# A change to a kernel

A Trainium2 kernel in raw Bass. Each change is traced through the code before it is run; then its result is given, and at the end why.

## The inputs

From the reference program:

~~~python
kernel_name = 'mk_sandwich_d1_jaxref_r4_0c3b91'
_drawn_inputs = setup_inputs
def setup_inputs(seed: int=0):
    np.random.seed(seed)
    _w = jnp.asarray
    def _L0_attn_setup():
        import jax, jax.numpy as jnp
        import numpy as np
        D_MODEL = 256
        H = 16
        DH = D_MODEL // H
        WIN = 7
        PAD = WIN // 2
        B, L = (2, 1024)
        key = jax.random.key(seed)
        ks = jax.random.split(key, 12)
        s = lambda k, shape: jax.random.normal(k, shape, dtype=jnp.float32) * 0.02
        return {'x': jax.random.normal(ks[0], (B, L, D_MODEL), dtype=jnp.float32), 'wq': s(ks[1], (D_MODEL, D_MODEL)), 'wk': s(ks[2], (D_MODEL, D_MODEL)), 'wv': s(ks[3], (D_MODEL, D_MODEL)), 'wo': s(ks[4], (D_MODEL, D_MODEL)), 'bo': s(ks[5], (D_MODEL,)), 'cw1': s(ks[6], (H, 32, 1)), 'cb1': s(ks[7], (H, 32)), 'cw2': s(ks[8], (H, 32, 32)), 'cb2': s(ks[9], (H, 32)), 'cw3': s(ks[10], (H, 1, 32)), 'cb3': s(ks[11], (H, 1))}
    _L0_attn_in = _L0_attn_setup()
    def _L0_ffn_setup():
        import jax, jax.numpy as jnp
        import numpy as np
        B, T, D, H, E = (4, 512, 256, 512, 8)
        TOP_K = int(E * 0.25)
        key = jax.random.key(seed)
        ks = jax.random.split(key, 6)
        x = jax.random.normal(ks[0], (B, T, D), dtype=jnp.float32)
        gate = jax.random.normal(ks[1], (D, E), dtype=jnp.float32)
        W1 = jax.random.normal(ks[2], (E, D, H), dtype=jnp.float32) * D ** (-0.5)
        b1 = jnp.zeros((E, H), dtype=jnp.float32)
        W2 = jax.random.normal(ks[3], (E, H, D), dtype=jnp.float32) * H ** (-0.5)
        b2 = jnp.zeros((E, D), dtype=jnp.float32)
        return {'x': x, 'gate': gate, 'W1': W1, 'b1': b1, 'W2': W2, 'b2': b2}
    _L0_ffn_in = _L0_ffn_setup()
    _d = {'L0_attn_x': _L0_attn_in['x'], 'L0_attn_wq': _L0_attn_in['wq'], 'L0_attn_wk': _L0_attn_in['wk'], 'L0_attn_wv': _L0_attn_in['wv'], 'L0_attn_wo': _L0_attn_in['wo'], 'L0_attn_bo': _L0_attn_in['bo'], 'L0_attn_cw1': _L0_attn_in['cw1'], 'L0_attn_cb1': _L0_attn_in['cb1'], 'L0_attn_cw2': _L0_attn_in['cw2'], 'L0_attn_cb2': _L0_attn_in['cb2'], 'L0_attn_cw3': _L0_attn_in['cw3'], 'L0_attn_cb3': _L0_attn_in['cb3'], 'L0_ffn_gate': _L0_ffn_in['gate'], 'L0_ffn_W1': _L0_ffn_in['W1'], 'L0_ffn_b1': _L0_ffn_in['b1'], 'L0_ffn_W2': _L0_ffn_in['W2'], 'L0_ffn_b2': _L0_ffn_in['b2']}
    _x0 = _d['L0_attn_x']
    _d['L0_attn_x'] = jax.random.normal(jax.random.fold_in(jax.random.key(seed), 1), (4, 1024, 256), dtype=_x0.dtype)
    del _x0
    return _d
def setup_inputs(seed=0):
    import zlib
    import numpy as np
    out = dict(_drawn_inputs(seed))
    spreads = {'L0_ffn_b1': (0.0, 0.1), 'L0_ffn_b2': (0.0, 0.1)}
    factors = {'L0_attn_cw1': 26.175,
     'L0_attn_cb1': 64.0,
     'L0_attn_cw2': 21.86,
     'L0_attn_cb2': 53.43,
     'L0_attn_cw3': 23.31,
     'L0_attn_cb3': 8.0}
    for name, (base, spread) in spreads.items():
        noise = np.random.default_rng([zlib.crc32(name.encode()), seed]).standard_normal(out[name].shape)
        drawn = base * np.exp(spread * noise) if base else spread * noise
        out[name] = jnp.asarray(drawn.astype(out[name].dtype))
    for name, factor in factors.items():
        out[name] = (out[name] * factor).astype(out[name].dtype)
    return out
~~~

## The kernel

This version passes the check below. Parts that the changes do not touch are left out, as marked.

~~~python
from contextlib import ExitStack
import concourse.bass as bass
from concourse import mybir
F32 = mybir.dt.float32
F32R = mybir.dt.float32r
BF16 = mybir.dt.bfloat16
I32 = mybir.dt.int32
ALU = mybir.AluOpType
ACT = mybir.ActivationFunctionType
AX = mybir.AxisListType
P = 128
ds = bass.ds
def even_up(n):
    return n + n % 2
def need(eng, sem, count):
    if isinstance(count, int) and count <= 0:
        return
    eng.wait_ge(sem, count)
def run_steps(eng, n, stages, unroll=2, reuse=2):
    first = min(lag for lag, _ in stages)
    stages = [(lag - first, stage) for lag, stage in stages]
    most = max(lag for lag, _ in stages)
    def step(t, at, edge):
        for lag, stage in stages:
            if not edge or 0 <= t - lag < n:
                stage(t - lag, (at - lag) % unroll)
    start = -(-(most + reuse) // unroll) * unroll
    turns = max(0, (n - start) // unroll)
    if turns < 2:
        start, turns = n + most, 0
    for t in range(start):
        step(t, t % unroll, True)
    if turns:
        with eng.Fori(0, turns) as i:
            for at in range(unroll):
                step(unroll * i + (start + at), at, False)
        for t in range(start + unroll * turns, n + most):
            step(t, t % unroll, True)
def build(nc, x, wqkvT, woT, bo, cw1, cb1, cw2, cb2, cw3, cb3, gate, w1, b1, w2, b2, consts, out):
    B, L, D = x.shape
    N = B * L
    NT = N // P
    H = cw1.shape[0]
    DH = D // H
    J = cw1.shape[1]
    WIN = 7
    PAD = WIN // 2
    WH = WIN * H
    KC = D // P
    E, _, F = w1.shape
    FC = F // P
    TOPK = E // 4
    ROOM = N + P
    TILES = N * TOPK // P + E - 1
    SPARE = (E - 1) * P
    EW = KC * F
    assert EW == FC * D and N == P * NT and L % NT == 0
    SEQP = L // NT
    LN_EPS = 1e-5
    scale = float(DH) ** -0.5
    C = 2
    NU = NT // C
    GROUP = NT // 4
    PW = 6
    G = 2 * C
    CODED = 5
    RW = D + 2
    LATE = NT - PAD
    rows_in = nc.dram_tensor("rows_in", [E * ROOM + SPARE, RW], F32, kind="Internal").ap()
    rows_back = nc.dram_tensor("rows_back", [TOPK * N + (TILES + 1) * P, D], F32, kind="Internal").ap()
    with ExitStack() as top:
        def sem(name):
            return top.enter_context(nc.semaphore(name))
        def sb(ctx, name, shape, dt=F32):
            return ctx.enter_context(nc.sbuf_tensor(name, shape, dt))
        def psum(ctx, name, shape, dt=F32):
            return ctx.enter_context(nc.psum_tensor(name, shape, dt))
# ... lines 78 to 93 left out
        def apart(eng, *waits):
            waits = [(s, n if isinstance(n, int) else eng.to_reg(n)) for s, n in waits]
            eng.wait_ge(s_const, 16)
            for s, n in waits:
                need(eng, s, n)
# ... lines 99 to 102 left out
        Q = sb(ctx, "Q", [P, NT, RW])
        K = sb(ctx, "K", [P, (NT + 2 * PAD) * D])
        V = sb(ctx, "V", [P, (NT + 2 * PAD) * D])
# ... lines 106 to 136 left out
        def carve(rows, *shape):
            n = 1
            for m in shape:
                n *= m
            flat, at = lend
            lend[1] += n
            assert lend[1] <= flat.shape[1]
            v = flat[0:rows, at:at + n]
            return v if len(shape) == 1 else v.rearrange("p (a b) -> p a b", b=shape[1])
# ... lines 146 to 275 left out
        M = 4
# ... lines 277 to 288 left out
        def experts(eng, body):
            for part in range(2):
                body(0, part)
            with eng.Fori(1, E - 1) as e:
                for part in range(2):
                    body(e, part)
            for part in range(2):
                body(E - 1, part)
        def end_lists(eng, tail, lo, hi):
            for e in range(lo, hi):
                first = eng.value_load(tails[0:1, e:e + 1], min_val=0, max_val=E * ROOM - P)
                eng.dma_start(rows_in[ds(first, P), :], fill[:, :]).then_inc(tail, 16)
        def stage4_sp(sp):
            def load_w(e, part):
                if part == 0:
                    apart(sp, (s_prod, G * e + G), (s_wraw[0], 16 * e))
                else:
                    apart(sp, (s_wvp, G * e + G), (s_wvd, G * e + G))
                src, raw_w = parts[part][0:2]
                sp.dma_start(raw_w[:, ds(e * EW, EW)].rearrange("p (e c f) -> p e c f", e=1,
                                                                c=src.shape[2]),
                             src[:, ds(e, 1)]).then_inc(s_wlast if isinstance(e, int) and
                                                        e + part == E else s_wraw[part], 16)
# ... lines 312 to 325 left out
            def load_rows(j, k):
                need(sp, s_xgp, j - 3)
                need(sp, s_xid, j - 3)
                first = sp.value_load(jobs[0:1, 1, ds(j, 1)], min_val=0,
                                      max_val=E * ROOM + SPARE - P)
                sp.dma_start(xg[:, k, :], rows_in[ds(first, P), :]).then_inc(s_xg[k], 16)
            run_steps(sp, TILES, [(0, load_rows)], 4, 4)
            for k in range(4):
                sp.wait_ge(s_yst[k], 16 * ((TILES + 3 - k) // 4))
# ... lines 335 to 339 left out
            def store_out(q, k):
                sp.wait_ge(s_fin, q + 1)
                sp.dma_start(ov[:, ds(q * M * D, M * D)], fin[:, k, :]).then_inc(s_out[k], 16)
            run_steps(sp, NT // M, [(0, store_out)], 4, 4)
            for k in range(4):
                sp.wait_ge(s_out[k], 16 * NT // M // 4)
        def stage4_act(act):
            def rows_high(j, k):
                act.wait_ge(s_xgp, j + 1)
                need(act, s_h, j - 1)
                k = k % 2
                nc.scalar.copy(xgh[:, k, :, :], psT[k][:, 0:D].rearrange("p (c m) -> p c m", c=KC)) \
                  .then_inc(s_xgh, 1)
            def hidden_high(j, k):
                act.wait_ge(s_hTp, j + 1)
                need(act, s_y, j - 1)
                k = k % 2
                nc.scalar.copy(hTh[:, k, :, :], psB[k][:, :].rearrange("p (c m) -> p c m", c=FC)) \
                  .then_inc(s_hTh, 1)
            def relu(j, k):
                act.wait_ge(s_h, j + 1)
                need(act, s_hTp, j - 1)
                k = k % 2
                nc.scalar.activation(hr[:, k, :], psA[k][:, 0:F], ACT.Relu).then_inc(s_hr, 1)
            run_steps(act, TILES, [(0, rows_high), (2, hidden_high), (1, relu)], 4)
            def norm4(q, k):
                act.wait_ge(s_nm4, q + 1)
                need(act, s_fin, q - 1)
                for m in range(M):
                    mv = nc.scalar.activation(nrm[:, k % 2, m * D:(m + 1) * D],
                                              moe[:, k % 4, m * D:(m + 1) * D], ACT.Identity,
                                              bias=nm4[:, k % 2, m:m + 1],
                                              scale=rs4[:, k % 2, m:m + 1])
                mv.then_inc(s_nrm, 1)
            def weigh(q, k):
                act.wait_ge(s_yp[k], 32)
                need(act, s_nrm, q - 3)
                for m in range(M):
                    t = q * M + m
                    nc.scalar.activation(moe[:, k % 4, m * D:(m + 1) * D], yp[:, 0, ds(t * D, D)],
                                         ACT.Identity, scale=gates[:, 0, ds(t, 1)]).then_inc(s_o1, 1)
            run_steps(act, NT // M, [(0, weigh), (2, norm4)], 8)
        def finish_unit(eng, eng_, q, k):
            need(eng, s_out[k], 4 * (q - k))
            eng_.tensor_tensor(fin[:, k, :], nrm[:, k % 2, :], xs[:, ds(q * M * D, M * D)],
                               ALU.add).then_inc(s_fin, 1)
        def stage4_dve(v, weights_of):
            def weights(j, k):
                if isinstance(j, int) and j == 3:
                    weights_of()
            def rows_low(j, k):
                v.wait_ge(s_xgh, j + 1)
                k2 = k % 2
                nc.vector.tensor_tensor(xgl[:, k2, :, :].rearrange("p c m -> p (c m)"), psT[k2][:, 0:D],
                                        xgh[:, k2, :, :].bitcast(F32).rearrange("p c m -> p (c m)"),
                                        ALU.subtract).then_inc(s_xgl, 1)
# ... lines 396 to 410 left out
            def hidden_low(j, k):
                v.wait_ge(s_hTh, j + 1)
                k = k % 2
                nc.vector.tensor_tensor(hTl[:, k, :, :].rearrange("p c m -> p (c m)"), psB[k][:, :],
                                        hTh[:, k, :, :].bitcast(F32).rearrange("p c m -> p (c m)"),
                                        ALU.subtract).then_inc(s_hTl, 1)
            def copy_out(j, k):
                v.wait_ge(s_y, j + 1)
                need(v, s_yst[k], 4 * (j - k))
                nc.vector.tensor_copy(ysb[:, k, :], psC[k % 2][:, 0:D]).then_inc(s_ys, 1)
            run_steps(v, TILES, [(0, rows_low), (2, hidden_low), (3, copy_out), (1, number), (1, weights)],
                      4, 4)
            def combine(q, k):
# ... lines 424 to 437 left out
                for m in range(M):
                    nc.vector.bn_aggr(mv4[:, b, m, :], st4[:, b, m, :]).then_inc(s_mv4, 1)
            run_steps(v, NT // M, [(0, combine)], 8)
            for q in range(NT // M - 2, NT // M):
                v.wait_ge(s_nrm, q + 1)
                v.wait_ge(s_fin, q)
                finish_unit(v, nc.vector, q, q % 4)
        def stage5_pool(pool):
            def scatter_back(j, k):
                apart(pool, (s_xid, j + 1), (s_ys, j + 1))
                nc.gpsimd.indirect_dma_start(
                    rows_back, bass.IndirectOffsetOnAxis(ap=xid[:, k:k + 1], axis=0),
                    ysb[:, k, :], None).then_inc(s_yst[k], 16)
            run_steps(pool, TILES, [(0, scatter_back)], 4)
            def rstd4(q, k):
                pair = lambda a: a.to_broadcast([P, M])
# ... lines 454 to 468 left out
            def finish(q, k):
                if q < NT // M - 2:
                    pool.wait_ge(s_nrm, q + 1)
                    finish_unit(pool, nc.gpsimd, q, k)
            run_steps(pool, NT // M, [(0, rstd4), (1, finish)], 4, 4)
        def stage4_pe(pe):
            pe.wait_ge(s_jobs, 2)
            pe.wait_ge(s_wlo[0], NU)
            pe.wait_ge(s_wlo[1], E)
            pe.wait_ge(s_bias, 7)
            def turn_rows(j, k):
                pe.wait_ge(s_xg[k], 4 * (j - k) + 16)
                need(pe, s_xgl, j - 1)
                transposes(pe, xg[:, k, :], psT[k % 2], KC).then_inc(s_xgp, 1)
            codes = {}
            def load_code(j, k):
                if k == 0 and (not isinstance(j, int) or 2 <= j <= TILES - CODED + 2):
                    codes["turn"] = pe.value_load(jobs[0:1, 2, ds(j, 1)], min_val=0,
                                                  max_val=E ** CODED - 1)
                    codes["from"] = j
            def expert(j, at):
                if isinstance(j, int):
                    if "from" not in codes or not 0 <= j - codes["from"] + 2 < CODED:
                        return pe.value_load(jobs[0:1, 0, j:j + 1], min_val=0, max_val=E - 1)
                    at = j - codes["from"] + 2
                return (codes["turn"] >> (at * (E.bit_length() - 1))) & (E - 1)
            def product(pe, bank, e, xh, xl, wh, wl, chunks, n, bias_at, low_ready):
                nc.tensor.matmul(bank, sel[:, ds(e * P, P)], bias[:, bias_at:bias_at + n],
                                 start=True, stop=False)
                for c in range(chunks):
                    w = ds(e * EW + c * n, n)
                    nc.tensor.matmul(bank, xh[:, c, :], wl[:, w], start=False, stop=False)
                    nc.tensor.matmul(bank, xh[:, c, :], wh[:, w], start=False, stop=False)
                low_ready()
                for c in range(chunks):
                    mm = nc.tensor.matmul(bank, xl[:, c, :], wh[:, ds(e * EW + c * n, n)],
                                          start=False, stop=(c == chunks - 1))
                return mm
            def hidden(j, k):
                apart(pe, (s_hr, j - 1),
                      (s_xgh, j + 1))
                at, k = (k + 1) % 4 + 1, k % 2
                product(pe, psA[k][:, 0:F], expert(j, at), xgh[:, k], xgl[:, k], w1h, w1l, KC, F, 0,
                        lambda: apart(pe, (s_xgl, j + 1))) \
                    .then_inc(s_h, 1)
            def turn_hidden(j, k):
                pe.wait_ge(s_hr, j + 1)
                need(pe, s_hTl, j - 1)
                k = k % 2
                transposes(pe, hr[:, k, :], psB[k], FC).then_inc(s_hTp, 1)
            def outp(j, k):
                apart(pe, (s_ys, j - 1),
                      (s_hTh, j + 1))
                at, k = (k + 2) % 4, k % 2
                product(pe, psC[k][:, 0:D], expert(j, at), hTh[:, k], hTl[:, k], w2h, w2l, FC, D, F,
                        lambda: apart(pe, (s_hTl, j + 1))) \
                    .then_inc(s_y, 1)
            run_steps(pe, TILES, [(0, load_code), (0, turn_rows), (2, turn_hidden), (1, hidden), (2, outp)], 4, 4)
        def proj_step(w, c):
            r = w * C + c
            return (r + LATE) % NT if isinstance(w, int) else r - PAD
        def weighted(eng, on, u, c, lo, hi):
            eng.wait_ge(s_fw, u + 1)
            need(eng, s_ws, C * u + c - 1)
            n = (hi - lo) * H
            return on.tensor_tensor(
                wval[:, c, lo * D:hi * D].rearrange("p (a d) -> p a d", d=DH),
                fw[:, c, lo * H:hi * H].rearrange("p (a o) -> p a o", o=1).to_broadcast([P, n, DH]),
                V[:, ds((u * C + c + lo) * D, (hi - lo) * D)].rearrange("p (a d) -> p a d", d=DH),
                ALU.mult)
        w_h = lambda a: a.rearrange("p c (w h) -> p c w h", h=H)
        SMALL = 6 + 3
        def transposes(pe, src, dst, chunks):
            for c in range(chunks):
                mm = nc.tensor.transpose(dst[:, c * P:(c + 1) * P], src[:, c * P:(c + 1) * P], ident)
            return mm
        block = top.enter_context(nc.Block())
        @block.sync
        def _(sp):
            sp.dma_start(con[:, :], consts).then_inc(s_const, 16)
            for n in (3, 0, 1, 2):
                m = GROUP * D
                sp.dma_start(xs[:, n * m:(n + 1) * m], xv[:, n * m:(n + 1) * m]).then_inc(s_x[n], 16)
                if n == 3:
                    sp.dma_start(wqkv[:, :, :], wqkvT.rearrange("(c p) n -> p c n", p=P)) \
                      .then_inc(s_wq, 16)
            sp.dma_start(wo[:, :, :], woT.rearrange("(c p) n -> p c n", p=P)).then_inc(s_w, 16)
            sp.dma_start(gatew[:, :, :], gate.rearrange("(c p) n -> p c n", p=P)).then_inc(s_w, 16)
            sp.wait_ge(s_halo0, 4)
            sp.wait_ge(s_qkvs, 2)
            for T in (K, V):
                for b in range(B):
                    lo, hi = b * SEQP, (b + 1) * SEQP
                    sp.dma_start(T[lo + 1:hi, 0:PAD * D],
                                 T[lo:hi - 1, NT * D:(NT + PAD) * D]).then_inc(s_halo[0], 16)
            sp.wait_ge(s_qkvs, 3)
            for T in (K, V):
                for b in range(B):
                    lo, hi = b * SEQP, (b + 1) * SEQP
                    sp.dma_start(T[lo:hi - 1, (NT + PAD) * D:(NT + 2 * PAD) * D],
                                 T[lo + 1:hi, PAD * D:2 * PAD * D]).then_inc(s_halo[1], 16)
            sp.wait_ge(s_iota, 3)
            sp.wait_ge(s_zero, 1)
            for n in range(E - 1):
                sp.dma_start(rows_in[E * ROOM + n * P:E * ROOM + (n + 1) * P, :],
                             fill[:, :]).then_inc(s_spare, 16)
            stage4_sp(sp)
        @block.gpsimd
        def _(pool):
            number = dict(allow_small_or_imprecise_dtypes=True)
            nc.gpsimd.iota(past[:, :], [[P, TILES]], base=0, channel_multiplier=0,
                           **number).then_inc(s_iota, 1)
            nc.gpsimd.iota(Q[:, :, D], [[1, NT]], base=0, channel_multiplier=NT,
                           **number).then_inc(s_iota, 1)
            nc.gpsimd.iota(fill[:, D:D + 1], [[1, 1]], base=N, channel_multiplier=1,
                           **number).then_inc(s_iota, 1)
            pool.wait_ge(s_const, 16)
            for i, n in enumerate((3, 0, 1, 2)):
                r = slice(n * GROUP, (n + 1) * GROUP)
                pool.wait_ge(s_mom0, 7 * i + 7)
                nc.gpsimd.tensor_tensor(ln0[:, 1, r], ln1s[:, 4, r], halves.to_broadcast([P, GROUP]),
                                        ALU.pow).then_inc(s_rstd0, 1)
                pool.wait_ge(s_rstd0, i + 1)
                nc.gpsimd.tensor_tensor(ln0[:, 0, r], ln1s[:, 0, r], ln0[:, 1, r],
                                        ALU.mult).then_inc(s_nm0, 1)
            def rstd(m, u, used):
                var = lmv[m][:, :, 1]
                mean = lmv[m][:, :, 0]
                pair = lambda a: a.to_broadcast([P, C])
                pool.wait_ge(s_lmv[m], C * u + C)
                nc.gpsimd.tensor_tensor(lve[m][:, :], var, pair(epss), ALU.add).then_inc(s_lve[m], 1)
                need(pool, s_lnm[m], u)
                nc.gpsimd.tensor_tensor(lneg[m][:, :], mean, pair(minus),
                                        ALU.mult).then_inc(s_lneg[m], 1)
                pool.wait_ge(s_lve[m], u + 1)
                for sem_, n in used:
                    need(pool, sem_, n)
                nc.gpsimd.tensor_tensor(lrs[m][:, :], lve[m][:, :], pair(halves),
                                        ALU.pow).then_inc(s_lrs[m], 1)
                pool.wait_ge(s_lneg[m], u + 1)
                pool.wait_ge(s_lrs[m], u + 1)
                nc.gpsimd.tensor_tensor(lnm[m][:, :], lneg[m][:, :], lrs[m][:, :],
                                        ALU.mult).then_inc(s_lnm[m], 1)
            def rstd2(u, k):
                rstd(0, u, ((s_x1, C * u),))
            def rstd3(u, k):
                rstd(1, u, ((s_xn2, u),))
            def weigh_exp(u, k):
                pool.wait_ge(s_exp, u + 1)
                need(pool, s_zs, u)
                need(pool, s_fw, u)
                nc.gpsimd.tensor_tensor(ew[:, 1], ew[:, 0],
                                        conn[:, :].rearrange("p (o a) -> p o a", o=1)
                                        .to_broadcast([P, C, WH]), ALU.mult).then_inc(s_wt, 1)
            def values(u, k):
                if not (isinstance(u, int) and u < NU // 4):
                    pool.wait_ge(s_halo[1], 16 * 2 * B)
                for c in range(C):
                    weighted(pool, nc.gpsimd, u, c, 0, PW).then_inc(s_wvp, 1)
            def send(g, n, rows=xr):
                for i in range(G):
                    nc.gpsimd.indirect_dma_start(
                        rows_in, bass.IndirectOffsetOnAxis(ap=slots[:, g, n, i:i + 1], axis=0),
                        rows[:, i, :], None).then_inc(s_scat, 16)
            def scatter(u, k):
                if k % 2 == 1:
                    apart(pool, (s_slots, u + 1), (s_rows, u + 1))
                    send(k // 2, 0, xr_last if isinstance(u, int) and u == NU - 1 else xr)
                elif not (isinstance(u, int) and u == 0):
                    send((k // 2 + 1) % 2, 1)
            def low1(u, k):
                if k % 2 == 1 and not (isinstance(u, int) and u >= NU - 3):
                    low1_of(u)
            def low1_of(u):
                pool.wait_ge(s_whi[0], u + 1)
                at = ds((u - 1) * (EW // 2), EW)
                nc.gpsimd.tensor_tensor(w1l[:, at], w1r[:, at], w1h[:, at].bitcast(F32),
                                        ALU.subtract).then_inc(s_wlo[0], 2)
            pool.wait_ge(s_cn, 15)
            pool.wait_ge(s_halo[0], 16 * 2 * B)
            run_steps(pool, NU, [(8, rstd2), (12, low1), (6, weigh_exp), (8, rstd3), (6, values),
                                 (11, scatter)], 4)
            send((NU // 2 + 1) % 2, 1, xr_last)
            for u in (NU - 3, NU - 1):
                low1_of(u)
            stage5_pool(pool)
        @block.vector
        def _(v):
            nc.vector.memset(fill[:, 0:D], 0.0)
            nc.vector.memset(fill[:, D + 1:RW], 0.0).then_inc(s_zero, 1)
            nc.vector.memset(ones1[:, :], 1.0).then_inc(s_zero, 1)
            nc.vector.memset(ones3[:, :], 1.0).then_inc(s_zero, 1)
            nc.vector.memset(onesb[:, :], 1.0).then_inc(s_zero, 1)
            nc.vector.memset(gm[:, G:G + 1, :], 0.0).then_inc(s_zero, 1)
            for T in (K, V):
                nc.vector.memset(T[:, 0:PAD * D], 0.0).then_inc(s_halo0, 1)
                nc.vector.memset(T[:, (NT + PAD) * D:(NT + 2 * PAD) * D], 0.0).then_inc(s_halo0, 1)
            v.wait_ge(s_const, 16)
            nc.vector.tensor_copy(tri[:, :], con[:, P:2 * P]).then_inc(s_zero, 1)
            nc.vector.tensor_copy(base[:, :], ebase).then_inc(s_zero, 1)
            def ln1(i, n):
                r = slice(n * GROUP, (n + 1) * GROUP)
                v.wait_ge(s_x[n], 16)
                for t in range(n * GROUP, (n + 1) * GROUP):
                    nc.vector.bn_stats(st0[:, t:t + 1, :], xs[:, t * D:(t + 1) * D]) \
                      .then_inc(s_stat0, 1)
                v.wait_ge(s_stat0, GROUP * (i + 1))
                mean, dif, dsq, m2, var = (ln1s[:, a, r] for a in range(5))
                col = [st0[:, r, a] for a in range(6)]
                nc.vector.tensor_tensor(mean, col[1], col[4], ALU.add).then_inc(s_mom0, 1)
                nc.vector.tensor_tensor(dif, col[1], col[4], ALU.subtract).then_inc(s_mom0, 1)
                nc.vector.tensor_tensor(m2, col[2], col[5], ALU.add).then_inc(s_mom0, 1)
                v.wait_ge(s_mom0, 7 * i + 3)
                nc.vector.tensor_tensor(dsq, dif, dif, ALU.mult).then_inc(s_mom0, 1)
                nc.vector.tensor_scalar(m2, m2, 1.0 / D, LN_EPS, ALU.mult, ALU.add) \
                  .then_inc(s_mom0, 1)
                v.wait_ge(s_mom0, 7 * i + 5)
                nc.vector.scalar_tensor_tensor(var, dsq, 0.25, m2, ALU.mult, ALU.add) \
                  .then_inc(s_mom0, 1)
                nc.vector.tensor_scalar(mean, mean, -0.5, None, ALU.mult).then_inc(s_mom0, 1)
            for i, n in enumerate((3, 0, 1, 2)):
                ln1(i, n)
            def put(a):
                return nc.vector.tensor_copy(bo3[:, :, :], a.rearrange("p (o d) -> p o d", o=1)
                                             .to_broadcast([3, C, D]))
            v.wait_ge(s_small, 16 * SMALL)
            put(bo_raw).then_inc(s_bo, 1)
            v.wait_ge(s_bo, 1)
            nc.vector.scalar_tensor_tensor(bo_mid, bo3[:, 0, :], later(0), bo_raw, ALU.mult,
                                           ALU.add).then_inc(s_bo, 1)
            v.wait_ge(s_bo, 2)
            put(bo_mid).then_inc(s_bo, 1)
            v.wait_ge(s_bo, 3)
            nc.vector.scalar_tensor_tensor(bo_low, bo3[:, 0, :], later(1), bo_mid, ALU.mult,
                                           ALU.add).then_inc(s_bo, 1)
            v.wait_ge(s_bo, 4)
            put(bo_low).then_inc(s_bo, 1)
            nc.vector.tensor_scalar(cn[:, 4, :], cn[:, 0, :], posn[0:WH, :], None,
                                    ALU.mult).then_inc(s_cn, 1)
            v.wait_ge(s_cn, 1)
            nc.vector.tensor_tensor(cn[:, 4, :], cn[:, 4, :], cn[:, 1, :], ALU.add).then_inc(s_cn, 1)
            v.wait_ge(s_cna, 1)
            nc.vector.tensor_tensor(cnw2[:, :, :], cnw2[:, :, :],
                                    cn[:, 5:6, :].to_broadcast([WH, J, J]), ALU.mult).then_inc(s_cn, 1)
            v.wait_ge(s_cn, 3)
            nc.vector.tensor_reduce(cn[:, 4, :], cnw2[:, :, :], AX.X, ALU.add).then_inc(s_cn, 1)
            v.wait_ge(s_cn, 4)
            nc.vector.tensor_tensor(cn[:, 4, :], cn[:, 4, :], cn[:, 2, :], ALU.add).then_inc(s_cn, 1)
            v.wait_ge(s_cna, 2)
            nc.vector.tensor_tensor(cn[:, 4, :], cn[:, 5, :], cn[:, 3, :], ALU.mult).then_inc(s_cn, 1)
            v.wait_ge(s_cn, 6)
            nc.vector.tensor_reduce(cnc[:, 1:2], cn[:, 4, :], AX.X, ALU.add).then_inc(s_cn, 1)
            v.wait_ge(s_cn, 7)
            nc.vector.tensor_tensor(cnc[:, 2:3], cnc[:, 1:2], cnc[:, 0:1], ALU.add).then_inc(s_cn, 1)
            v.wait_ge(s_cnp, 1)
            row = crow[:, 0, :]
            byh = lambda a: a.rearrange("p (w h) -> p h w", h=H)
            nc.vector.tensor_copy(row, psX2[0:1, 0:WH]).then_inc(s_cn, 1)
            v.wait_ge(s_cn, 9)
            nc.vector.tensor_reduce(csum[:, 0, :], byh(row), AX.X, ALU.max).then_inc(s_cn, 1)
            v.wait_ge(s_cn, 10)
            nc.vector.tensor_tensor(crow[:, 1, :].rearrange("p (w h) -> p w h", h=H),
                                    row.rearrange("p (w h) -> p w h", h=H),
                                    csum[:, 0:1, :].to_broadcast([1, WIN, H]),
                                    ALU.subtract).then_inc(s_cn, 1)
            v.wait_ge(s_cna, 3)
            nc.vector.tensor_reduce(csum[:, 1, :], byh(crow[:, 2, :]), AX.X, ALU.add).then_inc(s_cn, 1)
            v.wait_ge(s_cn, 12)
            nc.vector.reciprocal(csum[:, 2, :], csum[:, 1, :]).then_inc(s_cn, 1)
            v.wait_ge(s_cn, 13)
            nc.vector.tensor_tensor(crow[:, 1, :].rearrange("p (w h) -> p w h", h=H),
                                    crow[:, 2, :].rearrange("p (w h) -> p w h", h=H),
                                    csum[:, 2:3, :].to_broadcast([1, WIN, H]),
                                    ALU.mult).then_inc(s_cn, 1)
            v.wait_ge(s_cnp, 2)
            nc.vector.tensor_copy(conn[:, :], psL[:, 0:WH]).then_inc(s_cn, 1)
            v.wait_ge(s_cn, 15)
            v.wait_ge(s_halo[0], 16 * 2 * B)
            flat_c = lambda a: a.rearrange("p c d -> p (c d)")
            def multiply(c):
                def stage(u, k):
                    if c == 0:
                        v.wait_ge(s_qkvs, u + 4)
                        if not (isinstance(u, int) and u < NU // 4):
                            v.wait_ge(s_halo[1], 16 * 2 * B)
                    need(v, s_raw, C * u + c - 1)
                    nc.vector.tensor_tensor(
                        prod[:, c, :].rearrange("p (w d) -> p w d", w=WIN),
                        Q[:, ds(u * C + c, 1), 0:D]
                        .to_broadcast([P, WIN, D]),
                        K[:, ds((u * C + c) * D, WIN * D)].rearrange("p (w d) -> p w d", w=WIN),
                        ALU.mult).then_inc(s_prod, 1)
                return stage
            def reduce_heads(u, k):
                for c in range(C):
                    v.wait_ge(s_prod, C * u + c + 1)
                    need(v, s_low, u)
                    nc.vector.tensor_reduce(raw[:, c, :], prod[:, c, :].rearrange(
                        "p (a d) -> p a d", d=DH), AX.X, ALU.add).then_inc(s_raw, 1)
            def largest_score(u, k):
                v.wait_ge(s_raw, C * u + C)
                nc.vector.tensor_reduce(top_s[:, :, :], raw[:, :, :].rearrange(
                    "p c (w h) -> p c h w", h=H), AX.X, ALU.max).then_inc(s_max, 1)
            def lower(u, k):
                v.wait_ge(s_max, u + 1)
                need(v, s_exp, u)
                nc.vector.tensor_tensor(
                    w_h(low_s[:, :, :]), w_h(raw[:, :, :]),
                    top_s[:, :, :].rearrange("p c (o h) -> p c o h", o=1)
                    .to_broadcast([P, C, WIN, H]), ALU.subtract).then_inc(s_low, 1)
            def sums(u, k):
                v.wait_ge(s_wt, u + 1)
                need(v, s_den, u)
                nc.vector.tensor_reduce(
                    zs[:, :, :, :].rearrange("p n c h -> p (n c) h"),
                    ew[:, :, :, :].rearrange("p n c (w h) -> p (n c) h w", h=H),
                    AX.X, ALU.add).then_inc(s_zs, 1)
            def denominator(u, k):
                v.wait_ge(s_zs, u + 1)
                need(v, s_rden, u)
                nc.vector.scalar_tensor_tensor(flat_c(den[:, :, :]), flat_c(zs[:, 0]), 1e-9,
                                               flat_c(zs[:, 1]), ALU.mult,
                                               ALU.add).then_inc(s_den, 1)
            def invert(u, k):
                v.wait_ge(s_den, u + 1)
                need(v, s_fw, u)
                nc.vector.reciprocal(flat_c(rden[:, :, :]), flat_c(den[:, :, :])).then_inc(s_rden, 1)
            def attention_weights(u, k):
                v.wait_ge(s_rden, u + 1)
                need(v, s_wvd, C * u)
                need(v, s_wvp, C * u)
                nc.vector.tensor_tensor(
                    w_h(fw[:, :, :]), w_h(ew[:, 1]),
                    rden[:, :, :].rearrange("p c (o h) -> p c o h", o=1).to_broadcast([P, C, WIN, H]),
                    ALU.mult).then_inc(s_fw, 1)
            def values(u, k):
                for c in range(C):
                    weighted(v, nc.vector, u, c, PW, WIN).then_inc(s_wvd, 1)
            def row_stats(m, u, src, *waits):
                apart(v, (s_lmv[m], C * u), *waits)
                for c in range(C):
                    nc.vector.bn_stats(lst[m][:, c, :], src(c)).then_inc(s_lst[m], 1)
            def row_moments(m, u):
                apart(v, (s_lnm[m], u),
                      (s_lst[m], C * u + C))
                for c in range(C):
                    nc.vector.bn_aggr(lmv[m][:, c, :], lst[m][:, c, :]).then_inc(s_lmv[m], 1)
            def stats2(u, k):
                row_stats(0, u, lambda c: psY[:, c * D:(c + 1) * D], (s_wo, u + 1))
            def moments2(u, k):
                row_moments(0, u)
            def residual(u, k):
                v.wait_ge(s_xm, u + 1)
                v.wait_ge(s_lrs[0], u + 1)
                for c in range(C):
                    nc.vector.scalar_tensor_tensor(
                        xs[:, ds((u * C + c) * D, D)], psY[:, c * D:(c + 1) * D], lrs[0][:, c:c + 1],
                        xm[:, c, :], ALU.mult, ALU.add).then_inc(s_x1, 1)
            def stats3(u, k):
                row_stats(1, u, lambda c: xs[:, ds((u * C + c) * D, D)], (s_x1, C * u + C))
            def moments3(u, k):
                row_moments(1, u)
            V_ = nc.vector
# ... lines 832 to 835 left out
            PICKS, PLACES = 11, 5
            def group_step(u, n):
                return (u - 1) * ((PICKS + PLACES) // 2) + n
# ... lines 839 to 903 left out
            def low2(u, k):
                if isinstance(u, int) and u == NU - 1:
                    for e in range(E):
                        v.wait_ge(s_whi[1], e + 1)
                        at = slice(e * EW, (e + 1) * EW)
                        nc.vector.tensor_tensor(w2l[:, at], w2r[:, at], w2h[:, at].bitcast(F32),
                                                ALU.subtract).then_inc(s_wlo[1], 1)
            def split_bias(u, k):
                if not (isinstance(u, int) and u == NU - 1):
                    return
                GE = 3 * E
# ... lines 915 to 922 left out
                for n in range(3):
                    v.wait_ge(s_bias, 2 * n + 2)
                    nc.vector.tensor_copy(bias[0:GE, :], raw_b).then_inc(s_bias, 1)
                    if n < 2:
                        v.wait_ge(s_bias, 2 * n + 3)
                        nc.vector.scalar_tensor_tensor(raw_b, bias[0:GE, :], less(n), raw_b,
                                                       ALU.mult, ALU.add).then_inc(s_bias, 1)
            run_steps(v, NU, [
                (8, stats2), (6, multiply(0)), (8, moments2), (6, multiply(1)), (6, reduce_heads),
                (10, pick(0)), (11, place(0)), (6, largest_score),
# ... lines 933 to 935 left out
                (10, pick(5)), (6, sums), (10, pick(6)), (6, denominator), (10, pick(7)),
                (6, invert), (10, pick(8)), (6, attention_weights), (10, pick(9)), (6, values),
                (10, pick(10)), (10, pick(11)), (9, low2)], 4)
            step = [0]
            gz, gr, gsum = (gw[:, n, :] for n in range(3))
            gtwo = gw[:, 3:5, :]
            def jop(ins, last=True):
                step[0] += 1
                ins.then_inc(s_job, 1)
                if last:
                    v.wait_ge(s_job, step[0])
            def weights_of():
                jop(V_.reciprocal(gr, gz))
                over_n = lambda a: a.rearrange("p (o t) -> p o t", o=1).to_broadcast([P, TOPK, NT])
                jop(V_.tensor_tensor(gtwo, gtwo, over_n(gr), ALU.mult))
                jop(V_.tensor_tensor(gsum, gw[:, 3, :], gw[:, 4, :], ALU.add))
                jop(V_.tensor_scalar(gsum, gsum, 1e-12, None, ALU.max))
                jop(V_.reciprocal(gr, gsum))
                jop(V_.tensor_tensor(gates[:, :, :], gtwo, over_n(gr), ALU.mult))
# ... lines 955 to 979 left out
                jop(V_.scalar_tensor_tensor(code, code, float(E), ej(i), ALU.mult, ALU.add))
            jop(V_.tensor_copy(jobs[:, 2, 2:TILES - CODED + 3], code), last=False)
            V_.tensor_copy(jobs[:, 0, :], jf[0:1, 0, :]).then_inc(s_jobs, 1)
            jop(V_.tensor_scalar(mark[:, :], jf[:, 0, :], -1.0, float(E), ALU.mult, ALU.add))
            le = lgt[:, :, :]
            V_.tensor_tensor(le, le, gmax[:, 0, :].rearrange("p (t o) -> p t o", o=1)
                             .to_broadcast([P, NT, E]), ALU.subtract).then_inc(s_glow, 1)
            v.wait_ge(s_gexp, 2)
            jop(V_.tensor_reduce(gz, le, AX.X, ALU.add))
            stage4_dve(v, weights_of)
        @block.scalar
        def _(act):
            for dst, src in ((cn[:, 0, :], cw1.rearrange("h j a -> h (j a)")), (cn[:, 1, :], cb1),
                             (cnw2, cw2.rearrange("h j i -> h (j i)")), (cn[:, 2, :], cb2),
                             (cn[:, 3, :], cw3.rearrange("h a j -> h (a j)")), (cnc[:, 0:1], cb3)):
                if dst is cnw2:
                    dst = dst.rearrange("p j i -> p (j i)")
                n = src.shape[1]
                nc.scalar.dma_start(dst, src.rearrange("(o h) n -> o h n", o=1)
                                    .to_broadcast([WIN, H, n])).then_inc(s_small, 16)
            for n in range(3):
                nc.scalar.dma_start(bo_raw[n:n + 1, :], bo.rearrange("(a d) -> a d", a=1)) \
                  .then_inc(s_small, 16)
            def norm1(w, k):
                if isinstance(w, int):
                    t = w * C + C - 1 - PAD
                    act.wait_ge(s_nm0, 1 if t < 0 else min(t // GROUP + 2, 4))
                apart(act, (s_xTp, w))
                for c in range(C):
                    t = proj_step(w, c)
                    nc.scalar.activation(xn[:, c, :], xs[:, ds(t * D, D)], ACT.Identity,
                                         bias=ln0[:, 0, ds(t, 1)],
                                         scale=ln0[:, 1, ds(t, 1)]).then_inc(s_xn, 1)
            def evac_xT(w, k):
                act.wait_ge(s_xTp, w + 1)
                need(act, s_qkv, w)
                nc.scalar.copy(xnT[:, :, :, :].rearrange("p c k m -> p (c k m)"),
                               psX[:, :]).then_inc(s_xT, 1)
            def evac_qkv(w, k):
                act.wait_ge(s_qkv, w + 1)
                t = proj_step(w, 0)
                jumps = isinstance(w, int) and proj_step(w, C - 1) < t
                spans = [(0, 1), (1, C)] if jumps else [(0, C)]
                for a, b in spans:
                    t = proj_step(w, a)
                    nc.scalar.copy(Q[:, ds(t, b - a), 0:D],
                                   psQ[:, a * D:b * D].rearrange("p (c d) -> p c d", d=D))
                    for T, bank in ((K, psK), (V, psV)):
                        mv = nc.scalar.copy(T[:, ds((t + PAD) * D, (b - a) * D)], bank[:, a * D:b * D])
                mv.then_inc(s_qkvs, 4 if isinstance(w, int) and w == NU - 1 else 1)
            def expo(u, k):
                act.wait_ge(s_low, u + 1)
                need(act, s_zs, u)
                need(act, s_wt, u)
                nc.scalar.activation(ew[:, 0], low_s[:, :, :], ACT.Exp, scale=scale) \
                  .then_inc(s_exp, 1)
            def evac_attT(u, k):
                act.wait_ge(s_ws, C * u + C)
                need(act, s_wo, u)
                nc.scalar.copy(attT[:, :, :, :].rearrange("p k c m -> p (k c m)"),
                               psW[:, :]).then_inc(s_aT, 1)
            def shift_x(u, k):
                act.wait_ge(s_lnm[0], u + 1)
                need(act, s_x1, C * u)
                for c in range(C):
                    mv = nc.scalar.activation(xm[:, c, :], xs[:, ds((u * C + c) * D, D)],
                                              ACT.Identity, bias=lnm[0][:, c:c + 1])
                mv.then_inc(s_xm, 1)
            def norm3(u, k):
                apart(act, (s_x2p, u),
                      (s_keep, u), (s_lnm[1], u + 1))
                for c in range(C):
                    mv = nc.scalar.activation(xn2[:, c, :], xs[:, ds((u * C + c) * D, D)],
                                              ACT.Identity, bias=lnm[1][:, c:c + 1],
                                              scale=lrs[1][:, c:c + 1])
                mv.then_inc(s_xn2, 1)
            def keep(u, k):
                act.wait_ge(s_xn2, u + 1)
                nc.scalar.copy(Q[:, ds(u * C, C), 0:D], xn2[:, :, :]).then_inc(s_keep, 1)
            def stage_rows(u, k):
                if k == 1:
                    act.wait_ge(s_first, u + 1)
                    act.wait_ge(s_keep, u + 1)
                    if isinstance(u, int) and u == NU - 1:
                        staged = xr_last
                        act.wait_ge(s_wt, NU)
                    else:
                        staged = xr
                        need(act, s_scat, 16 * G * (u - 1))
                    nc.scalar.copy(staged[:, :, :], Q[:, ds(u * C - C, G), :]).then_inc(s_rows, 2)
                    act.wait_ge(s_rows, u + 1)
                    act.wait_ge(s_wraw[0], (u + 1) * 8)
                    at = ds((u - 1) * (EW // 2), EW)
                    nc.scalar.copy(w1h[:, at], w1r[:, at]).then_inc(s_whi[0], 2)
            def evac_x2T(u, k):
                act.wait_ge(s_x2p, u + 1)
                need(act, s_lg, u)
                nc.scalar.copy(x2T[:, :, :, :].rearrange("p c k m -> p (c k m)"),
                               psX[:, :]).then_inc(s_x2T, 1)
            def evac_logits(u, k):
                act.wait_ge(s_lg, u + 1)
                nc.scalar.copy(lgt[:, ds(u * C, C), :].rearrange("p c e -> p (c e)"),
                               psL[:, 0:C * E]).then_inc(s_lgs, 1)
            def connect(w, k):
                if isinstance(w, int) and w == 2:
                    for n in range(2):
                        act.wait_ge(s_cn, 3 * n + 2)
                        nc.scalar.activation(cn[:, 5, :], cn[:, 4, :], ACT.Gelu).then_inc(s_cna, 1)
                elif isinstance(w, int) and w == 3:
                    act.wait_ge(s_cn, 11)
                    nc.scalar.activation(crow[:, 2, :], crow[:, 1, :], ACT.Exp).then_inc(s_cna, 1)
            def high2(lo, hi):
                def stage(u, k):
                    if isinstance(u, int) and u == NU - 1:
                        if lo:
                            act.wait_ge(s_wlast, 16)
                            act.wait_ge(s_ws, NT)
                        else:
                            act.wait_ge(s_wraw[1], 16 * (E - 1))
                            act.wait_ge(s_low, NU)
                        for e in range(lo, hi):
                            at = slice(e * EW, (e + 1) * EW)
                            nc.scalar.copy(w2h[:, at], w2r[:, at]).then_inc(s_whi[1], 1)
                return stage
            IN_PROD = C * WIN * D // EW
            run_steps(act, NU, [(8, high2(IN_PROD, E)), (2, evac_qkv), (9, norm3), (1, evac_xT), (8, shift_x), (7, evac_attT),
                                (6, expo), (11, stage_rows), (9, evac_x2T), (9, evac_logits),
                                (9, keep), (0, norm1),
                                (7, high2(0, IN_PROD)), (0, connect)])
            act.wait_ge(s_job, 1)
            end_lists(act, s_tail[1], E // 2, E)
            act.wait_ge(s_glow, 1)
            nc.scalar.activation(lgt[:, :, :], lgt[:, :, :], ACT.Exp).then_inc(s_gexp, 1)
            nc.scalar.activation(gw[:, 3, :], gmax[:, 0, :], ACT.Exp, scale=0.0)
            nc.scalar.activation(gw[:, 4, :], gmax[:, 1, :], ACT.Exp).then_inc(s_gexp, 1)
            stage4_act(act)
        @block.tensor
        def _(pe):
            pe.wait_ge(s_const, 16)
            pe.wait_ge(s_zero, 7)
            def turn_x(w, k):
                pe.wait_ge(s_xn, C * w + C)
                need(pe, s_xT, w)
                need(pe, s_x2T, w - APART)
                for c in range(C):
                    mm = transposes(pe, xn[:, c, :], psX[:, c * D:(c + 1) * D], KC)
                mm.then_inc(s_xTp, 1)
            def qkv(w, k):
                pe.wait_ge(s_xT, w + 1)
                need(pe, s_qkvs, w)
                for n, bank in enumerate((psQ, psK, psV)):
                    for c in range(C):
                        for i in range(KC):
                            mm = nc.tensor.matmul(bank[:, c * D:(c + 1) * D], xnT[:, c, i, :],
                                                  wqkv[:, i, n * D:(n + 1) * D],
                                                  start=(i == 0), stop=(i == KC - 1))
                mm.then_inc(s_qkv, 1)
            def window_sum(u, k):
                need(pe, s_aT, u)
                for c in range(C):
                    pe.wait_ge(s_wvp, C * u + c + 1)
                    pe.wait_ge(s_wvd, C * u + c + 1)
                    for i in range(KC):
                        for w in range(WIN):
                            mm = nc.tensor.matmul(
                                psW[:, (i * C + c) * P:(i * C + c + 1) * P],
                                wval[:, c, w * D + i * P:w * D + (i + 1) * P], ident,
                                start=(w == 0), stop=(w == WIN - 1))
                    mm.then_inc(s_ws, 1)
            def out_product(u, k):
                pe.wait_ge(s_aT, u + 1)
                need(pe, s_x1, C * u)
                nc.tensor.matmul(psY[:, :], ones3[:, :], bo3[:, :, :].rearrange("p c d -> p (c d)"),
                                 start=True, stop=False)
                for c in range(C):
                    for i in range(KC):
                        mm = nc.tensor.matmul(psY[:, c * D:(c + 1) * D], attT[:, i, c, :], wo[:, i, :],
                                              start=False, stop=(c == C - 1 and i == KC - 1))
                mm.then_inc(s_wo, 1)
            def turn_x2(u, k):
                pe.wait_ge(s_xn2, u + 1)
                need(pe, s_x2T, u)
                pe.wait_ge(s_xT, min(u + APART + 1, NU) if isinstance(u, int) else u + APART + 1)
                for c in range(C):
                    mm = transposes(pe, xn2[:, c, :], psX[:, c * D:(c + 1) * D], KC)
                mm.then_inc(s_x2p, 1)
            def logits(u, k):
                pe.wait_ge(s_x2T, u + 1)
                need(pe, s_lgs, u)
                for c in range(C):
                    for i in range(KC):
                        mm = nc.tensor.matmul(psL[:, c * E:(c + 1) * E], x2T[:, c, i, :],
                                              gatew[:, i, :], start=(i == 0), stop=(i == KC - 1))
                mm.then_inc(s_lg, 1)
            def count_pairs(u, k):
                if k == 1:
                    pe.wait_ge(s_gmask, u + 1)
                    need(pe, s_slots, u - 1)
                    nc.tensor.matmul(psG[:, :, :], tri[:, :], gm[:, :, :], start=True, stop=False)
                    for t in range(G):
                        mm = nc.tensor.matmul(psG[:, t + 1:G + 1, :], onesb[:, :],
                                              gm[:, t:t + 1, :].to_broadcast([P, G - t, E]),
                                              start=False, stop=(t == G - 1))
                    mm.then_inc(s_gcnt, 2)
            def connect(w, k):
                if isinstance(w, int) and w == 2:
                    pe.wait_ge(s_cn, 8)
                    nc.tensor.matmul(psX2[0:1, 0:WH], cnc[:, 2:3], ident[0:WH, 0:WH], start=True,
                                     stop=True).then_inc(s_cnp, 1)
                elif isinstance(w, int) and w == 3:
                    pe.wait_ge(s_cn, 14)
                    nc.tensor.matmul(psL[:, 0:WH], ones1[:, :], crow[:, 1, :], start=True,
                                     stop=True).then_inc(s_cnp, 1)
                    pe.wait_ge(s_w, 32)
                    pe.wait_ge(s_bo, 5)
            pe.wait_ge(s_wq, 16)
            APART = 8
            run_steps(pe, NU, [(1, turn_x), (7, window_sum), (9, turn_x2), (7, out_product),
                               (9, logits), (1, qkv), (1, connect), (10, count_pairs)])
            stage4_pe(pe)
def kernel(L0_attn_x, L0_attn_wq, L0_attn_wk, L0_attn_wv, L0_attn_wo, L0_attn_bo, L0_attn_cw1, L0_attn_cb1,
           L0_attn_cw2, L0_attn_cb2, L0_attn_cw3, L0_attn_cb3, L0_ffn_gate, L0_ffn_W1, L0_ffn_b1,
           L0_ffn_W2, L0_ffn_b2):
    import numpy as np
    import concourse.bacc as bacc
    from concourse.bass_utils import run_bass_kernel_spmd
    wqkvT = np.concatenate([np.asarray(w).T for w in (L0_attn_wq, L0_attn_wk, L0_attn_wv)], axis=1)
    H, E, N = L0_attn_cw1.shape[0], L0_ffn_W1.shape[0], L0_attn_x.shape[0] * L0_attn_x.shape[1]
    p = np.arange(P)
    consts = np.zeros((P, 3 * P + 8 + E), np.float32)
    consts[:, 0:P] = np.eye(P)
    consts[:, P:2 * P] = p[:, None] < p[None, :]
    consts[:, 2 * P:2 * P + E] = E - np.arange(E)
    consts[:, 2 * P + E:2 * P + 2 * E] = np.arange(E) * (N + P)
    consts[:, 3 * P] = -0.5
    consts[:, 3 * P + 1] = -1.0
    consts[:, 3 * P + 5] = -1.0 * (p >= 1)
    consts[:, 3 * P + 6] = -1.0 * (p >= 2)
    consts[:, 3 * P + 7] = 1e-5
    consts[:, 3 * P + 2] = np.linspace(0.0, 1.0, 7, dtype=np.float32)[np.minimum(p // H, 6)]
    consts[:, 3 * P + 3] = -1.0 * (p >= E)
    consts[:, 3 * P + 4] = -1.0 * (p >= 2 * E)
    consts[:, 3 * P + 8:] = (p[:, None] % E == np.arange(E)) & (p[:, None] < 3 * E)
    arrays = {
        "x": L0_attn_x, "wqkvT": wqkvT, "woT": np.asarray(L0_attn_wo).T, "bo": L0_attn_bo,
        "cw1": L0_attn_cw1, "cb1": L0_attn_cb1, "cw2": L0_attn_cw2, "cb2": L0_attn_cb2,
        "cw3": L0_attn_cw3, "cb3": L0_attn_cb3, "gate": L0_ffn_gate, "w1": L0_ffn_W1,
        "b1": L0_ffn_b1, "w2": L0_ffn_W2, "b2": L0_ffn_b2, "consts": consts,
    }
    arrays = {f"in_{n}": np.ascontiguousarray(a) for n, a in arrays.items()}
    nc = bacc.Bacc("TRN2", target_bir_lowering=False, num_devices=1)
    args = [nc.dram_tensor(n, a.shape, mybir.dt.from_np(a.dtype), kind="ExternalInput").ap()
            for n, a in arrays.items()]
    out = nc.dram_tensor("out_x", L0_attn_x.shape, F32, kind="ExternalOutput").ap()
# ... lines 1234 to 1237 left out
~~~

## The check

Each version is built for the chip and then run in the instruction-level simulator with its race detector on. The run must end, and the outputs must be finite and agree with the reference within bounds. A version can fail by a data race, a semaphore race, a deadlock, NaN or inf, wrong values, a read of memory that it has not written, or a refusal by the build. The simulator fills memory that was never written with NaN and refuses most reads of bytes that still belong to an earlier tile. The race detector takes semaphore waits and drains, with what follows from them, as order. Queue order serves between TensorE's matmuls and transposes, except in the row-tile case below; on another engine it does not order a compute instruction's write after an earlier compute instruction's read, whatever the distance. It also counts as data races, when nothing orders them, two engines on one PSUM bank and 32-partition quadrant, reads included; two matmuls from different row tiles of one tiling mode into one bank and quadrant; and two Pool instructions in which different Q7 cores both read or both write the same 16 partitions, the cores being counted from each operand's start partition. A wait on an engine's compute instruction covers its earlier compute instructions. Most reads of SBUF or PSUM bytes last written under another tensor's name are refused, padding included.

## Change 1, to the kernel above

~~~diff
--- before.py
+++ after.py
@@ -646,7 +646,7 @@
                                         ALU.subtract).then_inc(s_wlo[0], 2)
             pool.wait_ge(s_cn, 15)
             pool.wait_ge(s_halo[0], 16 * 2 * B)
-            run_steps(pool, NU, [(8, rstd2), (12, low1), (6, weigh_exp), (8, rstd3), (6, values),
+            run_steps(pool, NU, [(12, low1), (6, weigh_exp), (8, rstd3), (6, values), (7, rstd2),
                                  (11, scatter)], 4)
             send((NU // 2 + 1) % 2, 1, xr_last)
             for u in (NU - 3, NU - 1):
@@ -1102,8 +1102,8 @@
                             nc.scalar.copy(w2h[:, at], w2r[:, at]).then_inc(s_whi[1], 1)
                 return stage
             IN_PROD = C * WIN * D // EW
-            run_steps(act, NU, [(8, high2(IN_PROD, E)), (2, evac_qkv), (9, norm3), (1, evac_xT), (8, shift_x), (7, evac_attT),
-                                (6, expo), (11, stage_rows), (9, evac_x2T), (9, evac_logits),
+            run_steps(act, NU, [(8, high2(IN_PROD, E)), (2, evac_qkv), (9, norm3), (1, evac_xT), (8, shift_x), (6, expo),
+                                (7, evac_attT), (11, stage_rows), (9, evac_x2T), (9, evac_logits),
                                 (9, keep), (0, norm1),
                                 (7, high2(0, IN_PROD)), (0, connect)])
             act.wait_ge(s_job, 1)
~~~

### Trace

1. Hunk 1, Pool's `run_steps`: `rstd2` goes from lag 8, first in the list, to lag 7, after `values` (lag 6) and before `scatter`. It touches `lve[0]`, `lneg[0]`, `lrs[0]`, `lnm[0]`, `s_lmv[0]`, `s_lnm[0]`, `s_x1`. Hunk 2, the scalar engine's list: `expo` (lag 6) goes ahead of `evac_attT` (lag 7). It touches `ew[:, 0]`, `low_s`, `attT`, `psW`, `s_exp`, `s_aT`.

2. Lags in `run_steps` are relative to the smallest of that engine. On Pool the smallest lag is 6 before and after, so `rstd2(u)` runs in trip u+1, after `weigh_exp(u+1)`, `rstd3(u-1)` and `values(u+1)`. Before, it ran in trip u+2, ahead of `weigh_exp(u+2)`. The move is therefore from the head of trip u+2 to near the tail of trip u+1; between the two places lie only `scatter(u-4)` (lag 11, trip u+1) and the loop edge. Before, `low1` also came after `rstd2`, so it is not crossed.

3. Does `rstd2(u)`, now ahead of `scatter(u-4)`, close a cycle? It waits `s_lmv[0] >= C*u + C`, posted by `moments2(u)` on the vector engine at lag 8. On that list trip u+8 begins `stats2(u)`, `multiply(0)(u+2)`, `moments2(u)`. These need `s_wo >= u+1`, `s_qkvs >= u+6`, `s_raw >= C*(u+2)-1`, `s_lnm[0] >= u`, and everything of vector trip u+7 before them.

4. Vector trip u+7 holds `multiply(u+1)`, `sums(u+1)` (needs `s_wt >= u+2`, `weigh_exp(u+1)`: earlier on Pool), `attention_weights(u+1)` (`s_wvp >= C*(u+1)`, `values(u)`: earlier), `values(u+1)`, and `pick`/`place` of u-3 and u-4. It also holds `stats2(u-1)`, `residual(u-1)` and row statistics of u-1 or so, which need `rstd2(u-1)` and perhaps `rstd3(u-2)`, both earlier on Pool. `place` is left out; whether it waits for `s_scat` is unseen. Were it to need one, `place(u-4)` in trip u+7 precedes `scatter(u-4)` and can only want older scatters: `scatter(u-5)` ran in Pool trip u. That stays ahead.

5. `s_wo >= u+1`: `out_product(u)` waits `s_aT >= u+1`, i.e. `evac_attT(u)`, needing `s_ws >= C*u+C` from `window_sum(u)`, needing `values(u)` on both engines. Pool's `values(u)` ran one trip earlier. `out_product` also needs `s_x1 >= C*u`, from `residual(u-1)`, resting on `rstd2(u-1)`. On Pool all are earlier.

6. The scalar engine: in trip T its order becomes `norm3(T-9)`, `evac_xT`, `shift_x(T-8)`, `expo(T-6)`, `evac_attT(T-7)`. `evac_attT(u)` is now behind `expo(u+1)`, which waits `s_low >= u+2`, `s_zs >= u+1`, `s_wt >= u+1`. `s_low` comes from `lower(u+1)` in vector trip u+7. Does vector trip u+7 up to `lower` need `evac_attT(u)`? Its `stats2(u-1)` needs `s_wo >= u`, so `evac_attT(u-1)`, an earlier trip. `multiply(u+1)` needs `s_qkvs >= u+5`, from `evac_qkv(u+4)` in scalar trip u+6. `residual(u-1)` needs `s_xm >= u`, `shift_x(u-1)`, in scalar trip u+7 ahead of `expo`. `lower` needs `s_exp >= u+1`, earlier. `pick(u-3)` consumes logits of u-3, evacuated in scalar trip u+6. No return path.

7. `shift_x(u)` in scalar trip u+8 waits `s_lnm[0] >= u+1`: `rstd2(u)`, now in Pool trip u+1 behind `weigh_exp(u+1)`, which waits `s_exp >= u+2`. That is `expo(u+1)`, scalar trip u+7: earlier. `rstd3(u-1)` waits `s_lmv[1]` from `moments3(u-1)`, whose lag is left out. If vector runs it in trip u+8 (lag 9), it needs `residual(u-1)`, `shift_x(u-1)` (scalar trip u+7). Before the change, `rstd3(u-1)` also preceded `rstd2(u)` on Pool, so this order is unaltered.

8. Does `scatter(u-4)` behind `rstd2(u)` feed it? Scalar `stage_rows(u')` with k==1 waits `s_scat >= 16*G*(u'-1)`. At trip u+7, `stage_rows(u-4)` needs 64*(u-5): `G` = 4 sends per scatter, so all scatters through u-6, with `scatter(u-5)` the last one in Pool trip u. Satisfied without `scatter(u-4)`.

9. Data: `rstd2` writes `lrs[0]` after `s_x1 >= C*u`; `lneg[0]` after `s_lnm[0] >= u`; `lnm[0]` rewrite against `shift_x(u-1)`'s read: `s_x1 >= C*u` implies `residual(u-1)`, which waited `s_xm >= u`. `lve[0]` rewrite against the older `pow`: `s_lmv[0] >= C*u+C` follows `row_moments`' `s_lnm[0] >= u`. All order is by semaphore, not place.

10. `expo` writes `ew[:, 0]` under `s_zs >= u` and `s_wt >= u`; `evac_attT` writes `attT` under `s_wo >= u`. Neither leans on the other. High2 pieces: `high2(0, IN_PROD)` waits `s_low >= NU`, still after.

11. Ends: TILES aside, NU = 16 with edge trips; `stage(t - lag)` skips outside 0..15. The Pool relative lags run 0..6, `unroll` 4, start 8, turns 2, covering t = 8..15; u from `rstd2` starts at 7. `rstd2` ignores k; `scatter` keeps lag 11, so its parity is intact.

12. Forecast: a pass. The riskiest is `rstd2(u)` one trip earlier, waiting on vector trip u+8 before `scatter(u-4)`; `need(act, s_scat, 16 * G * (u - 1))` asks only for older scatters. The hidden `place` lines leave some doubt.

Verdict before the run: it passes the check (chance of passing: 82 in 100).

### Result

The version passed the check.

## Why change 1 passed

A near version deadlocked:

~~~text
DeadlockException: Deadlock detected!
simulate(): machine quiescent with 5 timeline(s) still parked — deadlock:
  Core 0: PL waits for DVE, DVE waits for ACT, ACT waits for PL.
  The program has branches, so an instruction said to be still to come may never run.
  Core 0: PL is stuck at I-615 (EventSemaphore, just before kernel.py:630): slots_ready (Sem165) is 0 and must be >= 2. DVE I-1814 (TensorCopy, kernel.py:902) would add 2, but comes 4 instructions after I-1810, where DVE is stuck; 5 more instructions would add to it.
[cut]
~~~

From that version to this one:

~~~diff
--- before.py
+++ after.py
@@ -647,6 +647,6 @@
             pool.wait_ge(s_cn, 15)
             pool.wait_ge(s_halo[0], 16 * 2 * B)
-            run_steps(pool, NU, [(11, scatter), (8, rstd2), (12, low1), (6, weigh_exp), (8, rstd3),
-                                 (6, values)], 4)
+            run_steps(pool, NU, [(12, low1), (6, weigh_exp), (8, rstd3), (6, values), (7, rstd2),
+                                 (11, scatter)], 4)
             send((NU // 2 + 1) % 2, 1, xr_last)
             for u in (NU - 3, NU - 1):
@@ -1103,6 +1103,6 @@
                 return stage
             IN_PROD = C * WIN * D // EW
-            run_steps(act, NU, [(8, high2(IN_PROD, E)), (2, evac_qkv), (9, norm3), (1, evac_xT), (8, shift_x), (7, evac_attT),
-                                (6, expo), (11, stage_rows), (9, evac_x2T), (9, evac_logits),
+            run_steps(act, NU, [(8, high2(IN_PROD, E)), (2, evac_qkv), (9, norm3), (1, evac_xT), (8, shift_x), (6, expo),
+                                (7, evac_attT), (11, stage_rows), (9, evac_x2T), (9, evac_logits),
                                 (9, keep), (0, norm1),
                                 (7, high2(0, IN_PROD)), (0, connect)])
~~~

The rule comes from the code: each engine runs its queue in order, so a wait that cannot yet be met holds everything behind it. The delicate place is `rstd2(u)` against `scatter(u-4)` in one Pool trip. `(7, rstd2)` stands ahead of `(11, scatter)`, so `lnm[0]` is posted before Pool parks on slots. Its inputs rest on `values(u)` and `weigh_exp(u+1)`, which are earlier on Pool. `expo(u+1)` precedes `shift_x(u)` on the scalar engine.

The near version put `(11, scatter)` first and left `rstd2` at lag 8. Pool's smallest lag is 6, so `scatter(1)` headed the trip that also held `rstd2(4)`. Its wait `(s_slots, u + 1)` is the `slots_ready ... must be >= 2` at which Pool stuck. The vector engine was four instructions short of the copy that posts it and waited for the scalar engine, which waited for Pool. The message does not name those two waits. Likely they are `residual(4)` on `s_xm` and `shift_x(4)` on `act.wait_ge(s_lnm[0], u + 1)`, fed by `rstd2(4)` behind the parked scatter.

Here `rstd2(4)` runs a trip earlier, ahead of `scatter(0)`. The starting kernel was protected by `rstd2` at the head of the trip and `scatter` at its tail. The swap of `expo` and `evac_attT` is not needed to break the loop; alone it is not run.

On a chip. No chip run of this version is shown, and a pass in the simulator leaves that open.

The trace in hindsight. The forecast was right. Steps 3 to 5, with step 7, decide it: all that `rstd2(u)` awaits rests on earlier Pool work, and `scatter(u-4)` follows it. Step 8 is false in "all scatters through u-6": `scatter(0)` sends nothing and each later one adds 64, so 64*(u-5) needs scatters 1 through u-5. Its conclusion stands, since `scatter(u-5)` ran in Pool trip u.

Step 4 rested on the left-out `place` lines and the unseen lag of `residual`, step 7 on the unseen lag of `moments3`. The pass settles for the simulator that these close no cycle.

To carry over. When stages move within in-order software-pipelined lists, convert lags to trips on each engine and check that no stage whose wait depends, through other engines, on a later stage of its own queue comes to stand ahead of it.
